# A change to a kernel

A Trainium2 kernel in Tile. Each change is traced through the code before it is run; then its result is given, and at the end why.

## The inputs

The reference program's inputs, by name, type and shape:

~~~text
x: float32 [1, 2048, 256]
ctx_2048: float32 [1, 1601, 512]
mask_S_fk1: float32 [2048]
mask_S_fk0: float32 [2048]
L0_xattn_Wq: float32 [256, 1024]
L0_xattn_Wk: float32 [512, 1024]
L0_xattn_Wv: float32 [512, 1024]
L0_xattn_Wo: float32 [1024, 256]
L0_xattn_bo: float32 [256]
L0_xattn_token_indices_A: int32 [2]
L0_xattn_token_indices_B: int32 [2]
L1_xattn_wq: float32 [256, 256]
L1_xattn_wk: float32 [512, 64]
L1_xattn_wv: float32 [512, 64]
L1_xattn_wo: float32 [256, 256]
L1_xattn_norm_w: float32 [256]
L2_xattn_Wq: float32 [256, 1024]
L2_xattn_Wk: float32 [512, 1024]
L2_xattn_Wv: float32 [512, 1024]
L2_xattn_Wo: float32 [1024, 256]
L2_xattn_bo: float32 [256]
L2_xattn_token_indices_A: int32 [2]
L2_xattn_token_indices_B: int32 [2]
L3_xattn_Wq: float32 [256, 1024]
L3_xattn_Wk: float32 [512, 1024]
L3_xattn_Wv: float32 [512, 1024]
L3_xattn_Wo: float32 [1024, 256]
L3_xattn_bo: float32 [256]
L3_xattn_token_indices_A: int32 [2]
L3_xattn_token_indices_B: int32 [2]
~~~

## The kernel

This version passes the check below.

~~~python
from collections import deque, namedtuple
from contextlib import ExitStack
import concourse.bass as bass
import concourse.tile as tile
from concourse import mybir
from concourse.bass import ts
from concourse.masks import make_identity
from concourse._compat import with_exitstack
FP = mybir.dt.float32
BF = mybir.dt.bfloat16
I32 = mybir.dt.int32
AF = mybir.ActivationFunctionType
ALU = mybir.AluOpType
AX = mybir.AxisListType
PSUM = bass.MemoryType.PSUM
P = 128
QB = 512
SUPPRESS = 20.0
EPS = 1e-5
Piece = namedtuple("Piece", "run cost shared", defaults=(True,))
def spans(total, step):
    return [(a, min(step, total - a)) for a in range(0, total, step)]
@with_exitstack
def tile_cross_attention_stack(ctx: ExitStack, tc: tile.TileContext, t: dict, out: bass.AP):
    nc = tc.nc
    x, cond = t["x"], t["ctx_2048"]
    _, S, C = x.shape
    _, T, CT = cond.shape
    NQ = S // P
    NC = C // P
    NCT = CT // P
    NB = S // QB
    QT = QB // P
    TCH = spans(T, P)
    NT = len(TCH)
    TBK = spans(T, 512)
    NK = len(TBK)
    TAIL, NTAIL = TBK[-1]
    masked_names = ["L0_xattn_", "L2_xattn_", "L3_xattn_"]
    NP = 22
    const = ctx.enter_context(tc.tile_pool(name="const", bufs=1))
    weights = ctx.enter_context(tc.tile_pool(name="weights", bufs=2))
    heads = ctx.enter_context(tc.tile_pool(name="heads", bufs=2))
    probs = ctx.enter_context(tc.tile_pool(name="probs", bufs=NP))
    work = ctx.enter_context(tc.tile_pool(name="work", bufs=2))
    small = ctx.enter_context(tc.tile_pool(name="small", bufs=2))
    dram = ctx.enter_context(tc.tile_pool(name="dram", bufs=1, space=bass.MemoryType.DRAM))
    ps_o = ctx.enter_context(tc.tile_pool(name="ps_o", bufs=1, space=PSUM))
    ps_m = ctx.enter_context(tc.tile_pool(name="ps_m", bufs=1, space=PSUM))
    scores_pools = ctx.enter_context(ExitStack())
    ident = const.tile([P, P], FP, name="ident")
    make_identity(nc, ident)
    ones = const.tile([P, P], FP, name="ones")
    nc.vector.memset(ones, 1.0)
    class Scores:
        turn = 0
        def by_pairs(self):
            scores_pools.close()
            self.pairs = scores_pools.enter_context(tc.tile_pool(name="ps_s", bufs=2, space=PSUM))
            self.third = scores_pools.enter_context(tc.tile_pool(name="ps_b", bufs=1, space=PSUM))
            self.banks = None
        def singly(self):
            scores_pools.close()
            self.pairs = self.third = None
            self.banks = scores_pools.enter_context(tc.tile_pool(name="ps_t", bufs=6, space=PSUM))
        def pair(self, shape=(2, QB)):
            return self.pairs.tile([P, *shape], FP, name="s")
        def b(self):
            return self.third.tile([P, 2, QB], FP, name="b")
        def heads(self, three):
            if self.banks:
                return [self.banks.tile([P, 1, QB], FP, name="t") for _ in range(2)]
            self.turn += 1
            return [self.b() if three and self.turn % 3 == 0 else self.pair()]
    psum = Scores()
    psum.by_pairs()
    xs = const.tile([P, NB, NC, QB], FP, name="xs")
    x_rows = [probs.tile([P, QT, C], FP, name="p") for _ in range(NB)]
    for b in range(NB):
        nc.scalar.dma_start(
            out=x_rows[b], in_=x[0, ts(b, QB), :].rearrange("(n p) c -> p n c", p=P)
        )
    xT_dram = [dram.tile([NB, P, NC, QB], FP, name=f"xT{l}") for l in range(4)]
    ctxT_dram = dram.tile([P, NCT, T], FP, name="ctxT")
    NL = len(masked_names)
    NTOK = 4 * NL
    def token_numbers():
        idx = const.tile([P, NTOK], I32, name="tok_idx")
        for l, name in enumerate(masked_names):
            for s, which in ((0, "A"), (2, "B")):
                nc.sync.dma_start(
                    out=idx[:, 4 * l + s : 4 * l + s + 2],
                    in_=t[name + "token_indices_" + which]
                    .rearrange("(o s) -> o s", o=1).to_broadcast((P, 2)),
                )
        tok = const.tile([P, NTOK], FP, name="tok")
        nc.vector.tensor_copy(tok, idx)
        wrap = small.tile([P, NTOK], FP, name="wrap", bufs=1)
        nc.vector.tensor_scalar(wrap, tok, 0.0, float(T), ALU.is_lt, ALU.mult)
        nc.vector.tensor_tensor(tok, tok, wrap, ALU.add)
        return tok
    def key_order(tok):
        N = NT + NTAIL
        pos = probs.tile([P, N], FP, name="p")
        nc.gpsimd.iota(
            pos[:, :NT], pattern=[[P, NT]], base=0, channel_multiplier=1,
            allow_small_or_imprecise_dtypes=True,
        )
        nc.gpsimd.iota(
            pos[:, NT:], pattern=[[1, NTAIL]], base=TAIL, channel_multiplier=0,
            allow_small_or_imprecise_dtypes=True,
        )
        square = [P, NTOK, NTOK]
        def across(v):
            return v.rearrange("p (j o) -> p j o", o=1).to_broadcast(square)
        def along(v):
            return v.rearrange("p (o i) -> p o i", o=1).to_broadcast(square)
        before = probs.tile(square, FP, name="p")
        nc.gpsimd.memset(before, 1.0)
        nc.gpsimd.affine_select(
            before, before, pattern=[[1, NTOK], [-1, NTOK]], compare_op=ALU.is_gt, fill=0.0,
            base=0, channel_multiplier=0,
        )
        pair = probs.tile(square, FP, name="p")
        first = const.tile([P, NTOK], FP, name="first")
        keep = small.tile([P, NTOK], FP, name="keep", bufs=1)
        nc.vector.tensor_tensor(pair, across(tok), along(tok), ALU.is_equal)
        nc.vector.tensor_tensor(pair, pair, before, ALU.mult)
        nc.vector.tensor_reduce(first, pair, AX.X, ALU.max)
        nc.vector.tensor_scalar(first, first, 0.0, None, ALU.is_equal)
        nc.vector.scalar_tensor_tensor(first, tok, 0.0, first, ALU.is_ge, ALU.mult)
        nc.vector.scalar_tensor_tensor(first, tok, float(T), first, ALU.is_lt, ALU.mult)
        rank = const.tile([P, NTOK], FP, name="rank")
        nc.vector.tensor_tensor(pair, along(tok), across(tok), ALU.is_lt)
        nc.vector.tensor_tensor(pair, pair, along(first), ALU.mult)
        nc.vector.tensor_reduce(rank, pair, AX.X, ALU.add)
        count = small.tile([P, 1], FP, name="count", bufs=1)
        nc.vector.tensor_reduce(count, first, AX.X, ALU.add)
        where = small.tile([P, NTOK], FP, name="where", bufs=1)
        nc.vector.tensor_tensor(where, tok, rank, ALU.subtract)
        nc.vector.tensor_tensor(where, where, first, ALU.mult)
        nc.vector.tensor_scalar(keep, first, -4.0 * T, 4.0 * T, ALU.mult, ALU.add)
        nc.vector.tensor_tensor(where, where, keep, ALU.add)
        mine = small.tile([P, NTOK], FP, name="mine", bufs=1)
        nc.vector.tensor_tensor(mine, tok, first, ALU.mult)
        wide = [P, N, NTOK]
        def tokens_of(v):
            return v.rearrange("p (o j) -> p o j", o=1).to_broadcast(wide)
        def at_positions(v):
            return v.rearrange("p (n o) -> p n o", o=1).to_broadcast(wide)
        test = probs.tile(wide, FP, name="p")
        src = const.tile([P, N], FP, name="src")
        spec = probs.tile([P, N], FP, name="p")
        place = probs.tile([P, N], FP, name="p")
        nc.vector.tensor_tensor(test, at_positions(pos), tokens_of(where), ALU.is_ge)
        nc.vector.tensor_reduce(src, test, AX.X, ALU.add)
        nc.vector.tensor_tensor(src, src, pos, ALU.add)
        nc.vector.tensor_scalar(place, pos, count, float(T), ALU.add, ALU.subtract)
        nc.vector.scalar_tensor_tensor(src, place, 0.0, src, ALU.is_lt, ALU.mult)
        nc.vector.tensor_tensor(test, at_positions(place), tokens_of(rank), ALU.is_equal)
        nc.vector.tensor_tensor(test, test, tokens_of(mine), ALU.mult)
        nc.vector.tensor_reduce(spec, test, AX.X, ALU.add)
        nc.vector.tensor_tensor(src, src, spec, ALU.add)
        rows = const.tile([P, NT], I32, name="src_rows")
        nc.vector.tensor_copy(rows, src[:, :NT])
        return rows, src[:, NT:]
    def width(c):
        return sum(m for _, m in TCH[c : c + 2])
    def context_slice(c, held):
        a = TCH[c][0]
        n = width(c)
        ct = work.tile([P, NCT, 2 * P], FP, name="ct", bufs=3)
        nc.sync.dma_start(out=ct[:, :, :n], in_=ctxT_dram[:, :, a : a + n])
        held[c] = lambda k: ct[:, k, :n]
    def first_context_slice(i):
        tiles = [probs.tile([P, 2, 512], FP, name="p") for _ in range(NCT // 2)]
        a0, n0 = TBK[i]
        for c in range(4 * i, min(4 * i + 4, NT)):
            a, n = TCH[c]
            rows = probs.tile([P, CT], FP, name="p")
            nc.gpsimd.indirect_dma_start(
                out=rows[:n, :], out_offset=None, in_=cond[0],
                in_offset=bass.IndirectOffsetOnAxis(ap=src_rows[:n, c : c + 1], axis=0),
            )
            pt = psum.pair((NCT, P))
            for k in range(NCT):
                nc.tensor.transpose(pt[:, k, :n], rows[:n, ts(k, P)], ident[:n, :n])
            for k, ct in zip(range(0, NCT, 2), tiles):
                to = ct[:, :, a - a0 : a - a0 + n]
                if k:
                    nc.vector.tensor_copy(to, pt[:, k : k + 2, :n])
                else:
                    nc.scalar.copy(to, pt[:, k : k + 2, :n])
        for k, ct in zip(range(0, NCT, 2), tiles):
            nc.sync.dma_start(out=ctxT_dram[:, k : k + 2, a0 : a0 + n0], in_=ct[:, :, :n0])
        return lambda c, k: tiles[k // 2][
            :, k % 2, TCH[c][0] - a0 : TCH[c][0] - a0 + width(c)
        ]
    RA, RB, RE = 0, 3, 6
    HALVES = (0, 64)
    tail_keys = [const.tile([P, NTAIL], BF, name=f"tail_keys{l}") for l in range(NL)]
    bias_rows = const.tile([P, S], BF, name="bias_rows")
    def three_parts(src, shape, put):
        rest = src
        for i in range(2):
            part = small.tile([P, *shape], BF, name=f"part{i}")
            nc.vector.tensor_copy(part, rest)
            nc.vector.tensor_copy(put(i), part)
            less = small.tile([P, *shape], FP, name=f"less{i}")
            nc.vector.tensor_tensor(less, rest, part, ALU.subtract)
            rest = less
        nc.vector.tensor_copy(put(2), rest)
    def token_rows():
        masks = probs.tile([P, 2, NQ], FP, name="p")
        with nc.allow_non_contiguous_dma(reason="2048 values of a mask, once"):
            nc.sync.dma_start(out=masks[:, 0, :], in_=t["mask_S_fk1"].rearrange("(n p) -> p n", p=P))
            nc.sync.dma_start(out=masks[:, 1, :], in_=t["mask_S_fk0"].rearrange("(n p) -> p n", p=P))
        nc.vector.tensor_scalar(masks, masks, -1.0, 1.0, ALU.mult, ALU.add)
        nc.vector.tensor_scalar(masks, masks, -SUPPRESS, None, ALU.mult)
        bias_cols = probs.tile([P, QT, P], FP, name="p")
        nc.gpsimd.memset(bias_cols, 0.0)
        parts = probs.tile([P, 6, NQ], FP, name="p")
        for m in range(2):
            three_parts(masks[:, m, :], [NQ], lambda i: parts[:, 3 * m + i, :])
        row_of = small.tile([P, 2], FP, name="row_of", bufs=1)
        for j, (r0, r1) in enumerate(((RA, RB), (RB, RE))):
            for h in HALVES:
                nc.vector.tensor_reduce(
                    row_of[h : h + 64, j : j + 1], ident[h : h + 64, h + r0 : h + r1], AX.X, ALU.add
                )
        for b in range(NB):
            for h in HALVES:
                nc.vector.tensor_copy(
                    bias_cols[:, :, h + RA : h + RE],
                    parts[:, :, b * QT : (b + 1) * QT].rearrange("p r q -> p q r"),
                )
            pt = ps_m.tile([P, QT, P], FP, name="pm")
            for q in range(QT):
                nc.tensor.transpose(pt[:, q, :], bias_cols[:, q, :], ident)
            nc.vector.tensor_copy(bias_rows[:, ts(b, QB)], pt.rearrange("p a b -> p (a b)"))
        for l in range(NL):
            marks = probs.tile([P, 2, NTAIL], FP, name="p")
            for to, j in ((0, 0), (1, 2)):
                nc.vector.tensor_scalar(
                    marks[:, to, :], src_tail, tok[:, 4 * l + j : 4 * l + j + 1], None,
                    ALU.is_equal,
                )
                nc.vector.scalar_tensor_tensor(
                    marks[:, to, :], src_tail, tok[:, 4 * l + j + 1 : 4 * l + j + 2],
                    marks[:, to, :], ALU.is_equal, ALU.max,
                )
            only = probs.tile([P, NTAIL], FP, name="p")
            nc.vector.tensor_tensor(only, marks[:, 0, :], marks[:, 1, :], ALU.is_gt)
            nc.vector.tensor_scalar(tail_keys[l], only, row_of[:, 0:1], None, ALU.mult)
            nc.vector.scalar_tensor_tensor(
                tail_keys[l], marks[:, 1, :], row_of[:, 1:2], tail_keys[l], ALU.mult, ALU.add
            )
    bo_of = []
    with nc.allow_non_contiguous_dma(reason="columns of 256 values"):
        for name in masked_names:
            bo_of.append(const.tile([P, NC], FP, name="bo_" + name))
            nc.gpsimd.dma_start(out=bo_of[-1], in_=t[name + "bo"].rearrange("(k p) -> p k", p=P))
    normw = const.tile([P, NC], FP, name="normw")
    with nc.allow_non_contiguous_dma(reason="one column of 256 values"):
        nc.gpsimd.dma_start(out=normw, in_=t["L1_xattn_norm_w"].rearrange("(k p) -> p k", p=P))
    QUARTERS = (0, 32, 64, 96)
    den_rows = const.tile([P, 4], FP, name="den_rows")
    one_row = const.tile([P, 1], FP, name="one_row")
    sel = const.tile([64, 4, 4, 32], FP, name="sel")
    nc.gpsimd.memset(sel, 0.0)
    for h, r in enumerate(QUARTERS):
        nc.gpsimd.tensor_copy(den_rows[:, h : h + 1], ident[:, r + 16 : r + 17])
        nc.gpsimd.tensor_copy(
            sel[:, :, h, :16], ident[:64, :64].rearrange("p (g d) -> p g d", d=16)
        )
    nc.vector.tensor_reduce(one_row, den_rows, AX.X, ALU.add)
    factors = dram.tile([NB, P, QT], FP, name="factors")
    def two_values(v, wv, c, ct):
        f = wv.shape[2]
        chunks = TCH[c : c + 2]
        m = chunks[0][1]
        pv = ps_m.tile([P, QB // P, P], FP, name="pm")
        for d, (_, md) in enumerate(chunks):
            for k in range(NCT):
                nc.tensor.matmul(
                    pv[:md, d, :f], ct(k)[:, d * P : d * P + md], wv[:, k, :],
                    start=(k == 0), stop=(k == NCT - 1),
                )
        nc.scalar.copy(v[:m, c : c + len(chunks), :], pv[:m, : len(chunks), :f])
    class Block:
        pass
    class Masked:
        BLOCKS, HEADS = 8, 2
        SUBS = [(0, 1)]
        def __init__(self, l):
            self.l, self.name = l, masked_names[l]
        def load(self, n):
            u = Block()
            u.layer, u.n = self, n
            u.kT = u.v = None
            u.wq = weights.tile([P, NC, P], FP, name="wq")
            u.wk = weights.tile([P, NCT, P], FP, name="wk", bufs=1)
            u.wv = weights.tile([P, NCT, P], FP, name="wv", bufs=1)
            for to, w in ((u.wq, "Wq"), (u.wk, "Wk"), (u.wv, "Wv")):
                nc.sync.dma_start(
                    out=to,
                    in_=t[self.name + w][:, ts(n, P)].rearrange("(k p) f -> p k f", p=P),
                )
            return u
        def load_wo(self, u):
            u.wo = weights.tile([P, C], FP, name="wo")
            nc.sync.dma_start(out=u.wo, in_=t[self.name + "Wo"][ts(u.n, P), :])
        def projections(self, u):
            def keys(c, ct):
                if u.kT is None:
                    u.kT = heads.tile([P, T], FP, name="kT")
                a, n = TCH[c][0], width(c)
                pk = ps_m.tile([P, QB], FP, name="pm")[:, :n]
                for k in range(NCT):
                    nc.tensor.matmul(pk, u.wk[:, k, :], ct(k), start=(k == 0), stop=(k == NCT - 1))
                nc.scalar.copy(u.kT[:, a : a + n], pk)
            def values(c, ct):
                if u.v is None:
                    u.v = heads.tile([P, NT, P], FP, name="v")
                two_values(u.v, u.wv, c, ct)
            return keys, values
        def own_keys(self, u):
            return []
        def own_values(self, u):
            return []
        def query_pieces(self, unit):
            xt = unit.transposed_x()
            def queries():
                unit.q = heads.tile([P, QB], FP, name="q", bufs=3)
                pq = ps_m.tile([P, QB], FP, name="pm")
                for k in range(NC):
                    nc.tensor.matmul(
                        pq, unit.u.wq[:, k, :], xt[:, k, :], start=(k == 0), stop=(k == NC - 1)
                    )
                nc.scalar.mul(unit.q, pq, 64 ** -0.5)
            return [(7, Piece(queries, 2.0))]
    class Grouped:
        BLOCKS = 4
        SUBS = [(0, 1, 2, 3)]
        name = "L1_xattn_"
        ks = vs = None
        def load(self, n):
            u = Block()
            u.layer, u.n = self, n
            u.kT = u.v = None
            if n == 0:
                self.wk = weights.tile([P, NCT, 64], FP, name="wk", bufs=1)
                self.wv = weights.tile([P, NCT, 64], FP, name="wv", bufs=1)
                for to, w in ((self.wk, "wk"), (self.wv, "wv")):
                    nc.sync.dma_start(
                        out=to, in_=t[self.name + w].rearrange("(k p) f -> p k f", p=P)
                    )
            u.wq = weights.tile([P, NC, 4, 32], FP, name="wq")
            nc.gpsimd.memset(u.wq, 0.0)
            with nc.allow_non_contiguous_dma(reason="16 columns of a head at a time"):
                for k in range(NC):
                    nc.sync.dma_start(
                        out=u.wq[:, k, :, :16],
                        in_=t[self.name + "wq"][ts(k, P), ts(n, 64)].rearrange(
                            "p (h d) -> p h d", d=16
                        ),
                    )
            for k in range(NC):
                nc.gpsimd.tensor_scalar(
                    u.wq[:, k], u.wq[:, k], normw[:, k : k + 1], None, ALU.mult
                )
            return u
        def load_wo(self, u):
            u.wo = weights.tile([P, C], FP, name="wo")
            nc.gpsimd.memset(u.wo, 0.0)
            for h, r in enumerate(QUARTERS):
                nc.sync.dma_start(
                    out=u.wo[r : r + 16, :],
                    in_=t[self.name + "wo"][64 * u.n + 16 * h : 64 * u.n + 16 * h + 16, :],
                )
        def projections(self, u):
            if u.n:
                return None
            def keys(c, ct):
                if self.ks is None:
                    self.ks = heads.tile([64, T], FP, name="ks", bufs=1)
                a, n = TCH[c][0], width(c)
                pk = ps_m.tile([P, QB], FP, name="pm")[:64, :n]
                for k in range(NCT):
                    nc.tensor.matmul(
                        pk, self.wk[:, k, :], ct(k), start=(k == 0), stop=(k == NCT - 1)
                    )
                nc.scalar.copy(self.ks[:, a : a + n], pk)
            def values(c, ct):
                if self.vs is None:
                    self.vs = heads.tile([P, NT, 64], FP, name="vs", bufs=1)
                two_values(self.vs, self.wv, c, ct)
            return keys, values
        def own_keys(self, u):
            def spread(a, n):
                if u.kT is None:
                    u.kT = heads.tile([P, T], FP, name="kT")
                pk = ps_m.tile([P, QB], FP, name="pm")[:, :n]
                nc.tensor.matmul(
                    pk, sel[:, u.n].rearrange("p h d -> p (h d)"), self.ks[:, a : a + n],
                    start=True, stop=True,
                )
                nc.scalar.activation(u.kT[:, a : a + n], pk, AF.Identity, bias=one_row)
            return [Piece(lambda a=a, n=n: spread(a, n), n / 512) for a, n in TBK]
        def own_values(self, u):
            def spread():
                u.v = heads.tile([P, NT, 32], FP, name="v")
                nc.gpsimd.memset(u.v, 0.0)
                nc.gpsimd.memset(u.v[:, :, 16:17], 1.0)
                for c0, n, m in ((0, NT - 1, P), (NT - 1, 1, TCH[-1][1])):
                    nc.gpsimd.tensor_copy(
                        u.v[:m, c0 : c0 + n, :16], self.vs[:m, c0 : c0 + n, ts(u.n, 16)]
                    )
            return [Piece(spread, 0.0)]
        def query_pieces(self, unit):
            xt = unit.transposed_x()
            factor = work.tile([P, QB], FP, name="factor")
            src = factors[unit.b].rearrange("p q -> (p q)").rearrange("(o n) -> o n", o=1)
            nc.sync.dma_start(out=factor, in_=src.to_broadcast((P, QB)))
            def queries():
                unit.q = heads.tile([P, QB], FP, name="q", bufs=3)
                pq = ps_m.tile([P, QB], FP, name="pm")
                for k in range(NC):
                    nc.tensor.matmul(
                        pq, unit.u.wq[:, k].rearrange("p h d -> p (h d)"), xt[:, k, :],
                        start=(k == 0), stop=(k == NC - 1),
                    )
                nc.vector.tensor_tensor(unit.q, pq, factor, ALU.mult)
            return [(7, Piece(queries, 2.0))]
    layers = [Masked(0), Grouped(), Masked(1), Masked(2)]
    def first_x(b):
        pt = psum.pair()
        for k in range(NC):
            for q in range(QT):
                nc.tensor.transpose(pt[:, k, ts(q, P)], x_rows[b][:, q, ts(k, P)], ident)
        nc.scalar.copy(xs[:, b, 0, :], pt[:, 0, :])
        nc.vector.tensor_copy(xs[:, b, 1, :], pt[:, 1, :])
    def keep(l, b):
        nc.sync.dma_start(out=xT_dram[l][b], in_=xs[:, b])
    def norm_factors(l, b):
        held = {}
        def squares():
            held["x"] = work.tile([P, NC, QB], FP, name="xT")
            nc.scalar.activation(held["x"], xs[:, b], AF.Square)
        def rms():
            pt = ps_m.tile([P, QT], FP, name="pm")
            for q in range(QT):
                for k in range(NC):
                    nc.tensor.matmul(
                        pt[:, q : q + 1], held["x"][:, k, columns(q)], ones[:, :1],
                        start=(k == 0), stop=(k == NC - 1),
                    )
            by = small.tile([P, QT], FP, name="rms")
            nc.vector.tensor_scalar(by, pt, 16.0 / C, 16.0 * EPS, ALU.mult, ALU.add)
            nc.scalar.activation(by, by, AF.Sqrt)
            nc.vector.reciprocal(by, by)
            with nc.allow_non_contiguous_dma(reason="512 values, four at a time"):
                nc.sync.dma_start(out=factors[b], in_=by)
        return [
            (9, Piece(lambda: keep(l, b), 0.0)), (9, Piece(squares, 0.0)),
            (10, Piece(rms, 1.5)),
        ]
    def rows_out(b):
        pt = psum.pair((QT, C))
        for q in range(QT):
            for k in range(NC):
                nc.tensor.transpose(pt[:, q, ts(k, P)], xs[:, b, k, ts(q, P)], ident)
        rows = work.tile([P, QT, C], FP, name="ct", bufs=3)
        half = QT // 2
        nc.scalar.copy(rows[:, :half, :], pt[:, :half, :])
        nc.vector.tensor_copy(rows[:, half:, :], pt[:, half:, :])
        for q0 in (0, half):
            nc.sync.dma_start(
                out=out[0, b * QB + q0 * P : b * QB + (q0 + half) * P, :].rearrange(
                    "(n p) c -> p n c", p=P
                ),
                in_=rows[:, q0 : q0 + half, :],
            )
    def columns(q):
        return slice(q, QB, QT)
    def on_all_partitions(cols, to):
        n = cols.shape[1]
        rows = dram.tile([4, P, QT], FP, name="cols", bufs=4)[:n]
        with nc.allow_non_contiguous_dma(reason="1024 values, four at a time"):
            nc.sync.dma_start(out=rows.rearrange("h p q -> p h q"), in_=cols)
        for tile_, heads_ in to:
            src = rows[heads_].rearrange("(o h) p q -> o (h p q)", o=1)
            nc.sync.dma_start(out=tile_, in_=src.to_broadcast(tile_.shape))
    class Unit:
        def __init__(self, l, u, b, sub):
            self.l, self.u, self.b, self.sub = l, u, b, sub
            self.layer = u.layer
            self.pair = self.layer.SUBS[sub]
            self.masked = isinstance(self.layer, Masked)
            self.p = [None] * NT
        def rows(self, h):
            size = P // len(self.pair)
            return slice(size * h, size * h + size)
        def transposed_x(self):
            if self.masked and self.u.n == 0:
                return xs[:, self.b]
            xt = work.tile([P, NC, QB], FP, name="xT")
            nc.sync.dma_start(out=xt, in_=xT_dram[self.l][self.b])
            return xt
        def masked_scores(self, c):
            a, m = TCH[c]
            s = psum.pair()
            for h in range(2):
                r = self.rows(h)
                nc.tensor.matmul(
                    s[:m, h, :], self.u.kT[r, a : a + m], self.q[r, :],
                    start=True, stop=(a != TAIL),
                )
            if a == TAIL:
                for h in range(2):
                    r = self.rows(h)
                    nc.tensor.matmul(
                        s[:m, h, :], tail_keys[self.layer.l][r, :], bias_rows[r, ts(self.b, QB)],
                        start=False, stop=True,
                    )
            p = self.p[c] = probs.tile([P, 2, QB], FP, name="p")
            nc.scalar.copy(p[:m], s[:m])
            if c == 1:
                self.top = work.tile([P, 2, QB], FP, name="top", bufs=1)
                nc.vector.tensor_tensor(self.top, s, self.p[0], ALU.max)
            elif c:
                nc.vector.tensor_tensor(self.top[:m], s[:m], self.top[:m], ALU.max)
        def row_maxima(self, i, h, s):
            full = QT * (NK - 1)
            r = self.rows(h)
            if i < full:
                q, k = divmod(i, NK - 1)
                todo = [(q, *TBK[k], 0)]
            else:
                todo = [(q, TAIL, NTAIL, q * NTAIL) for q in range(QT)]
            for q, a, n, at in todo:
                nc.tensor.matmul(
                    s[:, at : at + n], self.q[r, columns(q)], self.u.kT[r, a : a + n],
                    start=True, stop=True,
                )
                yield
        def row_maximum(self, i, h, s):
            if i == 0 and h == 2:
                self.top = small.tile([P, 4, QT, NK], FP, name="row_top")
            of = slice(h, h + s.shape[1])
            q, k = divmod(i, NK - 1)
            if q < QT:
                nc.vector.tensor_reduce(self.top[:, of, q, k : k + 1], s, AX.X, ALU.max)
            else:
                nc.vector.tensor_reduce(
                    self.top[:, of, :, NK - 1],
                    s[:, :, : QT * NTAIL].rearrange("p h (q k) -> p h q k", k=NTAIL),
                    AX.X, ALU.max,
                )
        def maxima(self):
            ntop = small.tile([P, len(self.pair), QT], FP, name="ntop")
            if self.masked:
                pt = psum.pair((2, QT, P))
                for h in range(2):
                    for q in range(QT):
                        nc.tensor.transpose(pt[:, h, q, :], self.top[:, h, columns(q)], ident)
                nc.vector.tensor_reduce(ntop, pt, AX.X, ALU.max, negate=True)
                self.spread = work.tile([P, 2, QB], FP, name="spread", bufs=1)
                on_all_partitions(
                    ntop, [(self.spread.rearrange("n h q -> n (h q)"), slice(0, 2))]
                )
            else:
                nc.vector.tensor_reduce(ntop, self.top, AX.X, ALU.max, negate=True)
                on_all_partitions(
                    ntop,
                    [(self.q[r + 16 : r + 17, :], slice(h, h + 1)) for h, r in enumerate(QUARTERS)],
                )
        def maxima_spread(self):
            self.less = psum.b()
            nc.scalar.copy(self.less, self.spread)
        def subtract(self, c):
            m = TCH[c][1]
            nc.vector.tensor_tensor(self.p[c][:m], self.p[c][:m], self.less[:m], ALU.add)
        def masked_exp(self, c):
            m = TCH[c][1]
            p = self.p[c]
            nc.scalar.activation(p[:m], p[:m], AF.Exp)
            if c == 0:
                self.sums = work.tile([P, 2, QB], FP, name="sums")
                nc.gpsimd.tensor_copy(self.sums, p)
            else:
                nc.gpsimd.tensor_tensor(self.sums[:m], self.sums[:m], p[:m], ALU.add)
        def scores_again(self, c, h, s):
            a, m = TCH[c]
            r = self.rows(h)
            nc.tensor.matmul(
                s[:m], self.u.kT[r, a : a + m], self.q[r, :], start=True, stop=True
            )
            yield
        def grouped_exp(self, c, h, s):
            m = TCH[c][1]
            if h % 2 == 0:
                p = probs.tile([P, 2, QB], FP, name="p")
                self.p[c] = (self.p[c] or ()) + (p,)
            of = slice(h % 2, h % 2 + s.shape[1])
            nc.scalar.activation(self.p[c][h // 2][:m, of, :], s[:m], AF.Exp)
        def values(self, c, part=None):
            u = self.u
            _, m = TCH[c]
            if c == 0 and not part:
                self.po = ps_o.tile([P, QB], FP, name="po")
            for h in range(len(self.pair)):
                r = self.rows(h)
                if self.masked:
                    to, v, p = self.po[r, :], u.v[:m, c, r], self.p[c][:m, h, :]
                else:
                    at = ts(part, QB // 2)
                    to, v = self.po[r, at], u.v[:m, c, :]
                    p = self.p[c][h // 2][:m, h % 2, at]
                nc.tensor.matmul(
                    to, v, p, start=(c == 0 and not part), stop=(c == NT - 1 and part != 0)
                )
            if c == NT - 1 and part != 0:
                self.oT = work.tile([P, QB], FP, name="oT", bufs=1)
                nc.scalar.copy(self.oT, self.po)
        @property
        def last(self):
            return self.sub == len(self.layer.SUBS) - 1
        def denominators(self):
            rden = small.tile([P, len(self.pair), QT], FP, name="rden")
            if self.masked:
                h = 0
                for pt in psum.heads(False):
                    of = range(h, h + pt.shape[1])
                    pt = pt.rearrange("p h (q k) -> p h q k", k=P)
                    for h in of:
                        for q in range(QT):
                            nc.tensor.transpose(
                                pt[:, h - of[0], q, :], self.sums[:, h, columns(q)], ident
                            )
                    h += 1
                    nc.vector.tensor_reduce(rden[:, of[0] : h, :], pt, AX.X, ALU.add)
                nc.vector.reciprocal(rden, rden)
            else:
                pd = ps_m.tile([P, QT, 4], FP, name="pm")
                for q in range(QT):
                    nc.tensor.matmul(
                        pd[:, q, :], self.oT[:, columns(q)], den_rows, start=True, stop=True
                    )
                nc.vector.reciprocal(rden, pd.rearrange("p q h -> p h q"))
            self.by = work.tile([P, QB], FP, name="by", bufs=1)
            on_all_partitions(
                rden,
                [(self.by[self.rows(h)], slice(h, h + 1)) for h in range(len(self.pair))],
            )
        def divide(self):
            nc.gpsimd.tensor_tensor(self.oT, self.oT, self.by, ALU.mult)
        def project(self):
            k = 0
            for py in psum.heads(False):
                of = range(k, k + py.shape[1])
                for k in of:
                    nc.tensor.matmul(
                        py[:, k - of[0], :], self.u.wo[:, ts(k, P)], self.oT, start=True, stop=True
                    )
                k += 1
                if self.masked and self.u.n == self.layer.BLOCKS - 1:
                    for j in of:
                        bo, to = bo_of[self.layer.l][:, j : j + 1], xs[:, self.b, j, :]
                        nc.vector.scalar_tensor_tensor(
                            to, py[:, j - of[0], :], bo, to, ALU.add, ALU.add
                        )
                else:
                    to = xs[:, self.b, of[0] : k, :]
                    nc.vector.tensor_tensor(to, py, to, ALU.add)
        def finish(self):
            return [
                (3, Piece(self.denominators, 1.0, not self.masked)),
                (5, Piece(self.divide, 0.0)), (8, Piece(self.project, 2.0, False)),
            ]
    blocks = [(l, n) for l, layer in enumerate(layers) for n in range(layer.BLOCKS)]
    tok = token_numbers()
    made = {(0, 0): layers[0].load(0)}
    src_rows, src_tail = key_order(tok)
    units = []
    for i, (l, n) in enumerate(blocks):
        for b in range(NB):
            for sub in range(len(layers[l].SUBS)):
                units.append((i, b, sub))
    of = {}
    def unit_of(k):
        if k not in of:
            i, b, sub = units[k]
            of[k] = Unit(blocks[i][0], made[blocks[i]], b, sub)
        return of[k]
    for b in range(NB):
        first_x(b)
        keep(0, b)
        if b == 0:
            for _, piece in layers[0].query_pieces(unit_of(0)):
                piece.run()
    keys, values = layers[0].projections(made[0, 0])
    for i in range(NK):
        ct = first_context_slice(i)
        for c in range(4 * i, min(4 * i + 4, NT), 2):
            keys(c, lambda k: ct(c, k))
            values(c, lambda k: ct(c, k))
    layers[0].load_wo(made[0, 0])
    class Pieces:
        def __init__(self):
            self.fill, self.later = deque(), deque()
            self.due = {}
            self.credit = 0.0
        def at(self, step, found):
            for steps, piece in found:
                self.due.setdefault(step + steps, []).append(piece)
        def steps(self, steps, share, cost):
            self.credit = max(min(self.credit + share - cost, 2.5), -2.5)
            taken = False
            for step in steps:
                for piece in self.due.pop(step, ()):
                    piece.run()
                    self.credit -= piece.cost
                    taken |= piece.shared
            while self.fill and not taken and self.credit + cost >= self.fill[0].cost / 2:
                piece = self.fill.popleft()
                piece.run()
                self.credit -= piece.cost
                taken = piece.shared
        def release(self):
            self.fill.extend(self.later)
            self.later.clear()
        def flush(self):
            self.release()
            while self.fill:
                self.fill.popleft().run()
        def left(self):
            return sum(piece.cost for queue in (self.fill, self.later) for piece in queue)
    pieces = Pieces()
    def start_block(i):
        if i + 1 == len(blocks):
            return
        l, n = blocks[i + 1]
        layer = layers[l]
        nxt = made[l, n] = layer.load(n)
        loads, held = deque(), {}
        def chunks(make, cost):
            def piece(c):
                make(c, held[c])
                if loads:
                    loads.popleft()()
            loads.extend(lambda c=c: context_slice(c, held) for c in range(0, NT, 2))
            return [Piece(lambda c=c: piece(c), cost(c)) for c in range(0, NT, 2)]
        makers = layer.projections(nxt)
        first, second = [], []
        if makers:
            first = chunks(makers[0], lambda c: width(c) / P)
            second = chunks(makers[1], lambda c: float(len(TCH[c : c + 2])))
            for _ in range(3):
                loads.popleft()()
        first += layer.own_keys(nxt)
        second += layer.own_values(nxt)
        grouped = i and not isinstance(layers[blocks[i - 1][0]], Masked)
        (pieces.later if grouped else pieces.fill).extend(first)
        pieces.later.extend(second)
    def after(k):
        i, b, _ = units[k]
        l, n = blocks[i]
        if n + 1 < layers[l].BLOCKS or not of[k].last:
            return []
        if l + 1 == len(layers):
            return [(9, Piece(lambda: rows_out(b), 1.0))]
        if isinstance(layers[l + 1], Masked):
            return [(9, Piece(lambda: keep(l + 1, b), 0.0))]
        return norm_factors(l + 1, b)
    DELAY, LAG = 5, 2
    N = len(units) * NT
    class Step:
        def __init__(self, step):
            self.step = step
            self.ka, self.ca = divmod(step, NT)
            kb, self.cb = divmod(step - NT - DELAY, NT)
            self.kv, self.cv = divmod(step - NT - DELAY - LAG, NT)
            self.scoring = unit_of(self.ka) if self.ka < len(units) else None
            self.exping = of[kb] if 0 <= kb < len(units) else None
            self.valuing = of[self.kv] if 0 <= self.kv < len(units) else None
        def begin(self):
            if not self.scoring or self.ca:
                return
            i, b, sub = units[self.ka]
            place = b * len(self.scoring.layer.SUBS) + sub
            if place == 0:
                pieces.flush()
                start_block(i)
            if place == 2 and i + 1 < len(blocks):
                layers[blocks[i + 1][0]].load_wo(made[blocks[i + 1]])
        def end(self):
            if self.scoring and self.ca == 5 and self.ka + 1 < len(units):
                ahead = unit_of(self.ka + 1)
                pieces.at(self.step - self.ca, ahead.layer.query_pieces(ahead))
            if self.valuing and self.cv == NT - 1:
                k = self.kv
                pieces.at(self.step, self.valuing.finish() + after(k))
                if units[k + 1 : k + 2] and units[k + 1][0] != units[k][0]:
                    pieces.release()
        def share(self):
            if self.scoring:
                per_block = NB * len(self.scoring.layer.SUBS)
                i, b, sub = units[self.ka]
                left = per_block - (b * len(self.scoring.layer.SUBS) + sub) - self.ca / NT
                own = 7.0 if self.scoring.masked else 5.0
                spent = 1.0 if self.scoring.masked and self.ca == NT - 1 else 0.0
                return (pieces.left() + own * left) / (NT * left), spent
            return 0.0, 0.0
        def grouped(self, three):
            def bank(tiles, j):
                return tiles[j][:, 0, :] if len(tiles) == 2 else tiles[0][:, j, :]
            scoring = self.scoring if self.scoring and not self.scoring.masked else None
            exping = self.exping if self.exping and not self.exping.masked else None
            valuing = self.valuing if self.valuing and not self.valuing.masked else None
            for part in range(2):
                tops = psum.heads(three) if scoring else []
                exps = psum.heads(three) if exping else []
                of_tops, of_exps = 2 * (1 - part), 2 * part
                going = []
                for j in range(2):
                    if tops:
                        going.append(scoring.row_maxima(self.ca, of_tops + j, bank(tops, j)))
                    if exps:
                        going.append(exping.scores_again(self.cb, of_exps + j, bank(exps, j)))
                while going:
                    going = [of_head for of_head in going if next(of_head, going) is None]
                for j, tile_ in enumerate(tops):
                    scoring.row_maximum(self.ca, of_tops + j, tile_)
                for j, tile_ in enumerate(exps):
                    exping.grouped_exp(self.cb, of_exps + j, tile_)
                if valuing:
                    valuing.values(self.cv, part)
    def masked(unit):
        return unit and unit.masked
    for first in range(0, N + NT + DELAY + LAG + 16, 2):
        pair = [Step(first), Step(first + 1)]
        if any(masked(x.scoring) for x in pair):
            if psum.banks:
                psum.by_pairs()
        elif pair[0].exping and not pair[0].exping.masked and not psum.banks:
            psum.singly()
        kn, cn = divmod(first + 2 - NT - DELAY, NT)
        ahead = of[kn] if cn == 0 and 0 <= kn < len(units) and of[kn].masked else None
        three = not ahead and not any(masked(x.exping) for x in pair)
        for x in pair:
            x.begin()
        if first == 4:
            token_rows()
        for x in pair:
            if masked(x.exping):
                if x.cb == 0 and x is pair[1]:
                    x.exping.maxima_spread()
                x.exping.subtract(x.cb)
        for x in pair:
            if masked(x.scoring):
                x.scoring.masked_scores(x.ca)
        ends = all(masked(x.valuing) for x in pair) and pair[0].cv == NT - 1
        if ends:
            pair[0].valuing.values(NT - 1)
        for x in pair:
            if masked(x.exping):
                x.exping.masked_exp(x.cb)
        if ahead:
            ahead.maxima_spread()
        if not ends:
            for x in pair:
                if masked(x.valuing):
                    x.valuing.values(x.cv)
        together = [pair] if masked(pair[0].scoring) and masked(pair[1].exping) else [pair[:1], pair[1:]]
        for some in together:
            for x in some:
                x.grouped(three)
                x.end()
            shares = [x.share() for x in some]
            pieces.steps([x.step for x in some], *map(sum, zip(*shares)))
        if ends:
            pair[1].valuing.values(0)
        for x in pair:
            if x.scoring and x.ca == NT - 1:
                x.scoring.maxima()
    last = {}
    order = mybir.DependencyInfo(mybir.DependencyClass.NoSync, mybir.DependencyReason.DATA)
    for ins in nc.cur_bb.bb.instructions:
        if ins.engine in (nc.tensor.engine, nc.scalar.engine, nc.vector.engine):
            if ins.engine in last:
                tc.add_manual_dep(ins, last[ins.engine].name, order, reason="written order")
            last[ins.engine] = ins
_PARTS = {
    "L0_xattn_": ["Wq", "Wk", "Wv", "Wo", "bo", "token_indices_A", "token_indices_B"],
    "L1_xattn_": ["wq", "wk", "wv", "wo", "norm_w"],
    "L2_xattn_": ["Wq", "Wk", "Wv", "Wo", "bo", "token_indices_A", "token_indices_B"],
    "L3_xattn_": ["Wq", "Wk", "Wv", "Wo", "bo", "token_indices_A", "token_indices_B"],
}
_INS = ["x", "ctx_2048", "mask_S_fk1", "mask_S_fk0"] + [p + n for p, ns in _PARTS.items() for n in ns]
def kernel(**inputs):
    import numpy as _np
    import concourse.bacc as _bacc
    import concourse.tile as _tile
    from concourse import mybir as _mybir
    from concourse.bass_utils import run_bass_kernel_spmd as _run
    nc = _bacc.Bacc("TRN2", target_bir_lowering=False, num_devices=1)
    arrays, aps = {}, {}
    for name in _INS:
        a = _np.ascontiguousarray(inputs[name])
        arrays[f"in_{name}_dram"] = a
        aps[name] = nc.dram_tensor(
            f"in_{name}_dram", a.shape, _mybir.dt.from_np(a.dtype), kind="ExternalInput"
        ).ap()
    shape = arrays["in_x_dram"].shape
    out = nc.dram_tensor("out_0_dram", shape, _mybir.dt.float32, kind="ExternalOutput").ap()
    with _tile.TileContext(nc) as tc:
        tile_cross_attention_stack(tc, aps, out)
    r = _run(nc, [arrays], core_ids=[0])
    return r.results[0]["out_0_dram"]
~~~

## The check

Each version is built for the chip and then run in the instruction-level simulator with its race detector on. The run must end, and the outputs must be finite and agree with the reference within bounds. A version can fail by a data race, a semaphore race, a deadlock, NaN or inf, wrong values, a read of memory that it has not written, or a refusal by the build. The simulator fills memory that was never written with NaN and refuses most reads of bytes that still belong to an earlier tile. Tile gives a tile its slot at its first write; tiles of one tag take their slots in the order in which the code first writes them, while other ready work may be reordered; a deadlock over slots is found when the kernel is built.

## Change 1, to the kernel above

~~~diff
--- before.py
+++ after.py
@@ -338,7 +338,7 @@
                         pq, unit.u.wq[:, k, :], xt[:, k, :], start=(k == 0), stop=(k == NC - 1)
                     )
                 nc.scalar.mul(unit.q, pq, 64 ** -0.5)
-            return [(7, Piece(queries, 2.0))]
+            return [(11, Piece(queries, 2.0))]
     class Grouped:
         BLOCKS = 4
         SUBS = [(0, 1, 2, 3)]
@@ -462,8 +462,8 @@
             with nc.allow_non_contiguous_dma(reason="512 values, four at a time"):
                 nc.sync.dma_start(out=factors[b], in_=by)
         return [
-            (9, Piece(lambda: keep(l, b), 0.0)), (9, Piece(squares, 0.0)),
-            (10, Piece(rms, 1.5)),
+            (11, Piece(lambda: keep(l, b), 0.0)), (11, Piece(squares, 0.0)),
+            (12, Piece(rms, 1.5)),
         ]
     def rows_out(b):
         pt = psum.pair((QT, C))
@@ -674,9 +674,10 @@
                     to = xs[:, self.b, of[0] : k, :]
                     nc.vector.tensor_tensor(to, py, to, ALU.add)
         def finish(self):
+            last = 10 if self.masked else 8
             return [
-                (3, Piece(self.denominators, 1.0, not self.masked)),
-                (5, Piece(self.divide, 0.0)), (8, Piece(self.project, 2.0, False)),
+                (2 if self.masked else 3, Piece(self.denominators, 1.0, not self.masked)),
+                (5, Piece(self.divide, 0.0)), (last, Piece(self.project, 2.0, False)),
             ]
     blocks = [(l, n) for l, layer in enumerate(layers) for n in range(layer.BLOCKS)]
     tok = token_numbers()
@@ -714,19 +715,31 @@
         def at(self, step, found):
             for steps, piece in found:
                 self.due.setdefault(step + steps, []).append(piece)
-        def steps(self, steps, share, cost):
-            self.credit = max(min(self.credit + share - cost, 2.5), -2.5)
-            taken = False
+        def own(self, steps):
+            cost, taken = 0.0, False
             for step in steps:
                 for piece in self.due.pop(step, ()):
                     piece.run()
-                    self.credit -= piece.cost
-                    taken |= piece.shared
-            while self.fill and not taken and self.credit + cost >= self.fill[0].cost / 2:
+                    cost += piece.cost
+                    taken |= piece.shared and piece.cost > 0
+            return cost, taken
+        def pair(self, steps, pairs):
+            cost, taken = self.own(steps)
+            many = len(self.fill) + len(self.later) > pairs
+            while self.fill and not taken and (many or not cost):
+                piece = self.fill.popleft()
+                piece.run()
+                cost += piece.cost
+                taken = piece.shared and piece.cost > 0
+        def steps(self, steps, share):
+            self.credit = max(min(self.credit + share, 2.5), -2.5)
+            cost, taken = self.own(steps)
+            self.credit -= cost
+            while self.fill and not taken and self.credit >= self.fill[0].cost / 2:
                 piece = self.fill.popleft()
                 piece.run()
                 self.credit -= piece.cost
-                taken = piece.shared
+                taken = piece.shared and piece.cost > 0
         def release(self):
             self.fill.extend(self.later)
             self.later.clear()
@@ -769,9 +782,9 @@
         if n + 1 < layers[l].BLOCKS or not of[k].last:
             return []
         if l + 1 == len(layers):
-            return [(9, Piece(lambda: rows_out(b), 1.0))]
+            return [(11, Piece(lambda: rows_out(b), 1.0))]
         if isinstance(layers[l + 1], Masked):
-            return [(9, Piece(lambda: keep(l + 1, b), 0.0))]
+            return [(11, Piece(lambda: keep(l + 1, b), 0.0))]
         return norm_factors(l + 1, b)
     DELAY, LAG = 5, 2
     N = len(units) * NT
@@ -803,15 +816,15 @@
                 pieces.at(self.step, self.valuing.finish() + after(k))
                 if units[k + 1 : k + 2] and units[k + 1][0] != units[k][0]:
                     pieces.release()
+        def units_left(self):
+            per_block = NB * len(self.scoring.layer.SUBS)
+            _, b, sub = units[self.ka]
+            return per_block - (b * len(self.scoring.layer.SUBS) + sub) - self.ca / NT
         def share(self):
             if self.scoring:
-                per_block = NB * len(self.scoring.layer.SUBS)
-                i, b, sub = units[self.ka]
-                left = per_block - (b * len(self.scoring.layer.SUBS) + sub) - self.ca / NT
-                own = 7.0 if self.scoring.masked else 5.0
-                spent = 1.0 if self.scoring.masked and self.ca == NT - 1 else 0.0
-                return (pieces.left() + own * left) / (NT * left), spent
-            return 0.0, 0.0
+                left = self.units_left()
+                return (pieces.left() + 5.0 * left) / (NT * left)
+            return 0.0
         def grouped(self, three):
             def bank(tiles, j):
                 return tiles[j][:, 0, :] if len(tiles) == 2 else tiles[0][:, j, :]
@@ -872,13 +885,14 @@
             for x in pair:
                 if masked(x.valuing):
                     x.valuing.values(x.cv)
-        together = [pair] if masked(pair[0].scoring) and masked(pair[1].exping) else [pair[:1], pair[1:]]
-        for some in together:
-            for x in some:
-                x.grouped(three)
-                x.end()
-            shares = [x.share() for x in some]
-            pieces.steps([x.step for x in some], *map(sum, zip(*shares)))
+        together = masked(pair[0].scoring) and masked(pair[1].exping)
+        for x in pair:
+            x.grouped(three)
+            x.end()
+            if not together:
+                pieces.steps([x.step], x.share())
+        if together:
+            pieces.pair([first, first + 1], round(pair[0].units_left() * NT / 2))
         if ends:
             pair[1].valuing.values(0)
         for x in pair:
~~~

### Trace

1. The diff, hunk by hunk.
- `Masked.query_pieces`: queries due at offset 11 instead of 7; touches `q` (heads, 3 slots), `pm`, `xT`.
- `norm_factors`: `keep` and `squares` 9 to 11, `rms` 10 to 12; touches `xT_dram`, `xT`, `pm`, `rms` and the DRAM tile `factors`.
- `finish`: masked denominators 3 to 2, masked project 8 to 10; touches `sums`, `by`, `oT`, `wo`, `xs` and the pair banks.
- `Pieces`: `own`, `pair` and a new `steps`; they decide when fill pieces run (`kT`, `v`, `ct`, `pm`).
- `after`: `rows_out` and the masked `keep` 9 to 11.
- `units_left`/`share`: numbers only.
- Main loop: `together` now calls `pieces.pair`, otherwise `pieces.steps` per step.

2. The size of NT decides all offsets, so it is derived first. `row_maxima` has one index per chunk: `full = QT * (NK - 1)` whole ones plus one tail, hence NT = 4(NK-1)+1, which is 5, 9, 13, 17 and so on. A masked `p` is first written in `masked_scores` at step s and last read in `values` at s+NT+7. In a pair both scores come before both values, so NT+9 tiles are live. `NP = 22` gives NT <= 13. With 17, 26 tiles would be needed: the ACT copy into the 23rd waits on values that stand behind later scores on TensorE, and those need their PSUM slots emptied by that same ACT. The passing kernel excludes this.

3. Lower bound from the passing kernel. Unit k ends its values at step k·NT + (NT+7) + (NT-1) = NT(k+2)+6. The old `rms` came at +10. For NT = 9 that is 9(k+3)+7, after the `ca == 5` point of unit k+3 where the grouped layer asks for its factor. That would have failed already, and with NT = 5 `ca` never reaches 5, so the next unit's queries would never be registered. So NT = 13, NK = 4 and TAIL = 1536, with exactly 22 live `p` tiles, equal to NP.

4. Masked queries at 11. `end` at `ca == 5` registers them at `self.step - self.ca` plus 11, a future step, and the next unit scores at 13. `q` is written later than before, so its slot pressure falls. Closed.

5. Masked finish. Values end at 13(k+2)+6. Denominators come at +2 and read `sums`, whose last add was two steps before the end. Divide is at +5, project at +10 = 13(k+3)+3. The next `oT` is written at +13, after that project, so one slot suffices. `by` is written at +2 and read at +5. Closed.

6. Does `wo` with two slots still work? `load_wo` for block i+2 is at `ca` 0 of unit 4i+6, and the last project of block i is now at `ca` 3 of that unit (before: `ca` 1). The new load must wait for that project in both versions. The project needs `oT`, whose `by` DMA was issued in the previous unit, and the old `wo`; nothing behind the load feeds it. No cycle appears.

7. Does layer 3 see a complete `xs`? Project for b=0 of the last block of layer 2 is at 13(k0+3)+3; queries for unit k0+4 run at 13(k0+3)+11. Complete by then. From grouped to masked, project stays at +8, which is `ca` 1, also earlier. The masked `keep` at `ca` 4 precedes the next layer's first project, and the n=1 reload is a whole block later. Closed.

8. Grouped layer's factor: who writes `factors[b]` before it is read? The last block of layer 0 is n=7, units 28 to 31. Unit 28 (b=0) ends its values at 28·13+32 = 396. The pieces are then project at 406, `keep` and `squares` at 407, `rms` at 396+12 = 408. The only write of that row is in `rms`: `nc.sync.dma_start(out=factors[b], in_=by)`.

9. The reader: unit 32 is the first grouped one. Its `query_pieces` is called by `end` of step 31·13+5 = 408, and it immediately emits `nc.sync.dma_start(out=factor, in_=src.to_broadcast((P, QB)))` from `factors[0]`. Only `queries` is deferred as a piece; the DMA is not.

10. Order within step 408. The pair is (408, 409). Scoring is unit 31, masked; exping at 409 is unit (409-18)//13 = 30, masked; so `together` holds. The loop runs `x.grouped(three)` and `x.end()` for both, and only afterwards `pieces.pair([first, first + 1], ...)`, which pops 408 and runs `rms`. The read is thus written before the first write of the whole DRAM tile. Before the change `rms` was at 406, in an earlier pair, and the read found its data.

11. Could dependency tracking repair that? It orders accesses as the code writes them: the later `rms` store becomes a write after this read, never its producer. No earlier line writes `factors`, which has one use per b and one grouped layer. The other blocks are no better: for b=1, `rms` is due at 409+12 = 421, and unit 32 reaches `ca == 5` at 416+5 = 421. That step is not together, but `x.end()` still precedes `pieces.steps([x.step], ...)`. Those grouped b rows are read unwritten too.

12. `xT_dram[1][0]` in the same call: `keep` at 407 lies in pair (406, 407), before 408. For b=1, `keep` at 420 runs in its own `steps` before 421's `end`. Written in time. `xT` holds `squares` and the reload together, two slots, both drained by ordered TensorE work.

13. The new `Pieces` code. Due steps are always in the future and both paths pop every step; `fill` stays FIFO and `flush` at each block start empties it, so `wk`/`wv` with one slot and the `held` order survive. `v` pieces still wait for `release`. `units_left` is called only when pair[0] scores. `rows_out` is due at N-1+20+11 = N+30 and the loop goes to about N+36. Closed.

14. Weighing. The slot waits close. One fault remains and holds on every schedule: the factor DMA for unit 32 reads a DRAM tile that nothing has written. Its symptom should be the refusal of a read of unwritten memory; if the DRAM fill were merely copied, the NaN would go through `nc.vector.tensor_tensor(unit.q, pq, factor, ALU.mult)` instead. The former is met first, at the read itself.

Verdict before the run: it reads memory that it has not written, or goes out of bounds (chance of passing: 4 in 100).

### Result

The version produced NaN or inf.

~~~text
NonfiniteError: factors_133 has 65536 nan elements, 100%
~~~

## Trying a fix

Steps 8 to 11 of the trace hold this fault: the factor load for unit 32 is written in `end` of step 408, before the offset-12 `rms` stores `factors[0]`. The message's 65536 nan elements are that broadcast, 128 partitions times 512, all of `factors_133` read there. The repair must put `rms` one step earlier.

~~~diff
--- before.py
+++ after.py
@@ -464,5 +464,5 @@
         return [
             (11, Piece(lambda: keep(l, b), 0.0)), (11, Piece(squares, 0.0)),
-            (12, Piece(rms, 1.5)),
+            (11, Piece(rms, 1.5)),
         ]
     def rows_out(b):
~~~

The four `rms` pieces fall at 407, 420, 433 and 446, the loads at 408, 421, 434 and 447. Steps 407 and 433 close earlier pairs; 420 and 446 run in their own `pieces.steps` before the next `end`. Project, one step earlier, and `squares`, listed first, still precede `rms`. The risk is three pieces sharing a step, with `pm` in one slot, or a second fault hidden by the NaN; the slot waits look acyclic. Chance of passing: 86 in 100.

The patched version passed the check.

The passing run bears out the cause, in the simulator only; the patched version was not run on a chip. The patch cures the fault: each row's store is now written before its first load. It gives up one step of the delay of `rms`; the other hunks stay, none tested alone. "The repair must put `rms` one step earlier" is too narrow: issuing the `factor` load inside `queries`, at step 410 for unit 32, would also place it after the store.

## Why change 1 failed

Tile takes the order of a store and a load of one DRAM tile from the order in which the code writes them: a store written later can only follow the load, never feed it. Before the change the offset 10 kept `rms` two steps ahead of the load.

On a chip the read would take whatever HBM held, so the factors would be wrong there too.

The trace in hindsight. The cause was right, but the symptom was ranked wrongly. Steps 8 to 10 decided it.

Step 14 is false in "The former is met first, at the read itself": the run reported NaN in `factors`, with no refusal of an unwritten read.

Step 11 is false in "which has one use per b": each `factors[b]` is written once, but `query_pieces` reads it in each of the four grouped blocks. This does not change its conclusion, since the first of those reads still comes before the write.

The message settles that this float32 DRAM tile, read before any write, shows here as NaN. The patched version, which keeps the other delays, supports the closed slot and order doubts in the simulator. No step rested on left-out lines.

To carry over. When a change delays a deferred piece that writes a tile, compute its step against the step at which the reader's instruction is emitted. On a tie, check whether `end` or the popping of due pieces comes first in the loop. Where `together` holds, treat both steps of the pair as a tie, since both `end` calls come before `pieces.pair`.
